# A change to a kernel

A Trainium2 kernel in raw Bass. Each change is traced through the code before it is run; then its result is given, and at the end why.

## The inputs

From the reference program:

~~~python
kernel_name = 'mk_decoder_postln_d2_seqx_r4_aec3b8'
~~~

The reference program's inputs, by name, type and shape:

~~~text
x: float32 [32, 128, 256]
ctx_1024: float32 [32, 128, 256]
mask_BxS2_bk0: bool [32, 128]
L0_attn_a_param: float32 [256]
L0_attn_w_in: float32 [8, 32, 32]
L0_attn_b_in: float32 [8, 32]
L0_attn_w_a: float32 [8, 32, 32]
L0_attn_b_a: float32 [8, 32]
L0_xattn_Wq: float32 [256, 256]
L0_xattn_Wk: float32 [256, 256]
L0_xattn_Wv: float32 [256, 256]
L0_ffn_wg: float32 [256, 8]
L0_ffn_w1: float32 [8, 256, 1024]
L0_ffn_b1: float32 [8, 1024]
L0_ffn_w2: float32 [8, 1024, 256]
L0_ffn_b2: float32 [8, 256]
L1_attn_wq: float32 [256, 2, 128]
L1_attn_wk: float32 [256, 2, 128]
L1_attn_wv: float32 [256, 2, 128]
L1_attn_wo: float32 [2, 128, 256]
L1_xattn_Wq: float32 [256, 256]
L1_xattn_bq: float32 [256]
L1_xattn_Wk: float32 [256, 256]
L1_xattn_bk: float32 [256]
L1_xattn_Wv: float32 [256, 256]
L1_xattn_bv: float32 [256]
L1_xattn_Wo: float32 [256, 256]
L1_xattn_bo: float32 [256]
L1_ffn_hasher_w: float32 [32, 256]
L1_ffn_keys: float32 [64, 32]
L1_ffn_values_down: float32 [64, 256, 32]
L1_ffn_values_up: float32 [64, 32, 256]
L1_ffn_scale: float32 [1]
~~~

## The kernel

This version passes the check below. Parts that the changes do not touch are left out, as marked.

~~~python
from contextlib import ExitStack
import numpy as np
import concourse.bass as bass
from concourse import mybir
F32 = mybir.dt.float32
BF16 = mybir.dt.bfloat16
F32R = mybir.dt.float32r
I32 = mybir.dt.int32
U8 = mybir.dt.uint8
ALU = mybir.AluOpType
ACT = mybir.ActivationFunctionType
AX = mybir.AxisListType.X
P = 128
B, S, D = 32, 128, 256
NC_ = D // P
UB = 2
T = UB * S
# ... lines 18 to 27 left out
NH, HD = 16, 16
# ... lines 29 to 73 left out
    at, parts, where = 0, [], {}
# ... lines 75 to 79 left out
class Arena:
    def __init__(self, nc, start, tile, size):
        self.nc, self.start, self.tile, self.size, self.at = nc, start, tile, size, 0
    def reset(self, at=0):
        self.at = at
    def take(self, shape, rounded=None):
        n = int(np.prod(shape[1:]))
        if rounded:
            self.at = -(-self.at // 8) * 8
        assert self.at + n <= self.size, (self.at + n, self.size)
        self.at += n
        if rounded:
            return self.view(rounded, self.at - n, shape)
        return self.shaped(self.tile[:, self.at - n:self.at], shape)
    def view(self, name, at, shape):
        n = int(np.prod(shape[1:]))
        tile = self.nc.alloc_sbuf_tensor_at(name, [P, n], F32R, offset=self.start + 4 * at)
        return self.shaped(tile[:, :], shape)
# ... lines 98 to 107 left out
        self.fixed = isinstance(i, int)
# ... lines 109 to 116 left out
    def back(self, k):
        return Unit(self.i, self.c - k, self.m)
# ... lines 119 to 131 left out
def done(eng, sem, u, per=1):
    if u.fixed and u.n < 0:
        return
    eng.wait_ge(sem, (u.n + 1) * per)
# ... lines 136 to 143 left out
def decoder(nc, a, where, out):
    ctx = ExitStack()
    with ctx:
# ... lines 147 to 149 left out
        def sem(name):
            in_use.append(nc.alloc_semaphore(name))
            return in_use[-1]
# ... lines 153 to 155 left out
        def bank(k):
            return psum[:, k, :]
# ... lines 158 to 178 left out
        w = {n: arena_w.take([P, NC_, D]) for n in
             ("L0_xattn_Wq", "L0_xattn_Wk", "L0_xattn_Wv", "L1_attn_wq", "L1_attn_wk", "L1_attn_wv",
# ... lines 181 to 198 left out
        ARENA_X, ARENA_Y = 23040, 14464
        arena_x = Arena(nc, -(-nc.sbuf_base // 32) * 32, sb("arena_x", [P, ARENA_X]), ARENA_X)
        arena_y = Arena(nc, -(-nc.sbuf_base // 32) * 32, sb("arena_y", [P, ARENA_Y]), ARENA_Y)
# ... lines 202 to 221 left out
        at = 0
# ... lines 223 to 229 left out
        for g, name in enumerate(("L0_attn_w_in", "L0_attn_w_a")):
# ... lines 231 to 239 left out
        for name in ("L1_attn_wq", "L1_attn_wk", "L1_attn_wv"):
# ... lines 241 to 255 left out
        def add(engine, part):
            phases[engine].append(part)
        def run_layer():
            with nc.Block() as block:
                @block.sync
                def _(eng):
                    for part in phases["sync"]:
                        part(eng)
                @block.tensor
                def _(eng):
                    for part in phases["tensor"]:
                        part(eng)
                @block.scalar
                def _(eng):
                    for part in phases["scalar"]:
                        part(eng)
                @block.vector
                def _(eng):
                    for part in phases["vector"]:
                        part(eng)
                @block.gpsimd
                def _(eng):
                    for part in phases["gpsimd"]:
                        part(eng)
# ... lines 280 to 398 left out
        def chunks(ap):
            return ap.rearrange("p (c t) -> p c t", c=NC_)
# ... lines 401 to 406 left out
        def low_part(dst, src, high):
            return nc.vector.tensor_tensor(dst, src, high.bitcast(F32), ALU.subtract)
        def matmul_split(dst, left, right, start, stop):
            for k, (a_, b_) in enumerate(((0, 0), (0, 1), (1, 0))):
                ins = nc.tensor.matmul(dst, left[a_], right[b_], start=start and k == 0, stop=stop and k == 2,
                                       skip_group_check=True)
            return ins
# ... lines 414 to 427 left out
        arena_y.reset(12800)
        A["r2"] = arena_y.take([P, UB, D])
        A["sc"] = arena_y.take([P, 2, UB, S])
# ... lines 431 to 473 left out
        def a_tensor(pe):
            pe.wait_ge(s_vec, 1)
            pe.wait_ge(s_mask, 1)
            def project(dst, name, src, par=False):
                for m in range(NC_):
                    for c in range(NC_):
                        ws = w[name][:, c, m::2] if par else w[name][:, c, m * P:(m + 1) * P]
                        ins = nc.tensor.matmul(dst[:, m * T:(m + 1) * T], ws, src[:, c, :],
                                               start=(c == 0), stop=(c == NC_ - 1))
                return ins
            def step(t):
# ... lines 485 to 515 left out
                if u4:
# ... lines 517 to 520 left out
                    project(bank(5), "L0_xattn_Wk", A["cF"][:, u4.p], par=True).then_inc(a_k, 1)
# ... lines 522 to 528 left out
                if u4:
                    done(pe, a_x1F, u4)
                    done(pe, a_qp, u4.back(1), 2)
                    project(bank(4), "L0_xattn_Wq", A["x1F"][:, u4.p], par=True).then_inc(a_q, 1)
# ... lines 533 to 572 left out
        def a_scalar(act):
            act.wait_ge(s_setup, N_DECAY)
            act.wait_ge(a_init, 2)
            def step(t):
# ... lines 577 to 608 left out
                if u6:
                    done(act, aT_x2, u6)
                    done(act, a_logit, u6.back(2))
                    nc.scalar.activation(A["x2F"][:, u6.p], chunks(bank(0)), ACT.Copy).then_inc(a_x2F, 1)
                if u3:
                    done(act, aT_x1, u3)
                    done(act, a_q, u3.back(2))
                    nc.scalar.activation(A["x1F"][:, u3.p], chunks(bank(1)), ACT.Copy).then_inc(a_x1F, 1)
                if u6:
                    done(act, a_logit, u6)
                    nc.scalar.activation(logits[:, bass.ds(u6.n * UB, UB), :],
                                         bank(7)[:, 256:256 + UB * E0].rearrange("p (b e) -> p b e", e=E0),
                                         ACT.Copy).then_inc(a_lg, 1)
                if u4:
                    done(act, a_v, u4)
                    done(act, a_ret, u4.back(2))
                    nc.scalar.activation(A["v"][:, u4.p], seqs(bank(6)), ACT.Copy).then_inc(a_vs, 1)
                if u3:
# ... lines 627 to 629 left out
                    nc.scalar.activation(A["cF"][:, u3.p], chunks(bank(3)), ACT.Copy).then_inc(a_cF, 1)
                if u0:
                    done(act, aT_x, u0)
                    done(act, a_r1, u0.back(2))
                    nc.scalar.activation(A["xF"][:, u0.p], chunks(bank(2)), ACT.Copy).then_inc(a_xF, 1)
# ... lines 635 to 773 left out
        arena_y.reset(10240)
        KV["cF"] = arena_y.take([P, 4, NC_, T])
# ... lines 776 to 780 left out
        def r_vector(dve):
# ... lines 782 to 801 left out
            assert k[0] == RV_GAP
# ... lines 803 to 829 left out
            for part in range(R_PARTS):
                at = slice(part * n, (part + 1) * n)
# ... lines 832 to 837 left out
                first = (part * n) % B
# ... lines 839 to 854 left out
            nc.tensor.matmul(bank(0), table("before"), oh, start=True, stop=True)
            nc.tensor.matmul(bank(1), table("ones"), oh, start=True, stop=True).then_inc(r_rank, 1)
        def r_slot_rows(pe, part):
            pe.wait_ge(r_oh, 2 * (part + 1))
            n = KB // R_PARTS
            for k in range(part * n, (part + 1) * n):
                ins = nc.tensor.matmul(bank(6)[:, 0:NB + 1], R["lane_oh"][:, k, :], R["block_id"][:, k, :],
                                       start=(k == 0), stop=(k == KB - 1))
            if part == R_PARTS - 1:
# ... lines 864 to 890 left out
        def kv_scalar(act):
            def step(u):
                done(act, kv_p, u)
                landed4(act, kv_st, u.back(4))
                nc.scalar.activation(KV["kv"][:, u.c % 4, 0], bank(2 + 2 * u.p), ACT.Copy).then_inc(kv_s, 1)
                nc.scalar.activation(KV["kv"][:, u.c % 4, 1], bank(3 + 2 * u.p), ACT.Copy).then_inc(kv_s, 1)
# ... lines 897 to 922 left out
        arena_y.reset()
# ... lines 924 to 930 left out
        M["w"] = arena_y.take([P, 2, 2, WN])
        M["w_high"] = arena_y.view("m_w_high", 0, [P, 2, 2, WN])
        M["w1_low"] = arena_y.take([P, 2, WN], "m_w1_low")
        M["w2_low"] = arena_x.take([P, 2, WN], "m_w2_low")
        M["piece"] = arena_y.take([P, WN // 4], "m_piece")
# ... lines 936 to 1014 left out
        def m_scalar(act):
            def step(t):
# ... lines 1017 to 1033 left out
                if u0:
                    done(act, m_T, u0)
                    done(act, m_hp, u0.back(2), HC)
                    for c in range(NC_):
                        nc.scalar.activation(M["xF"][:, u0.p, 0, c, :], bank(c), ACT.Copy).then_inc(m_xh, 1)
            pipelined(act, TILES, 1, step, unroll=4, peel=4)
        M_BEFORE = 4
        def split_piece(dve, v, which, k):
# ... lines 1042 to 1046 left out
            nc.vector.tensor_copy(M["piece"], M["w"][:, buf, which, at]).then_inc(m_wa, 1)
            dve.wait_ge(m_wa, n + 1)
            low_part(low, M["w"][:, buf, which, at], M["piece"]).then_inc(m_wb, 1)
            dve.wait_ge(m_wb, n + 1)
            nc.vector.tensor_copy(M["w_high"][:, buf, which, at], M["piece"].bitcast(F32)).then_inc(m_ws, 1)
        def m_vector(dve):
            def step(t):
                u = t.at(1, TILES)
                if u:
                    v = u.back(-2)
                    more = not (v.fixed and v.n >= TILES)
                    if u.c % 2 == 0:
                        done(dve, m_hs, u.back(3), HC)
                        nc.vector.tensor_scalar(b1_e[:, (u.c // 2) % 2, :],
                                                vec[:, bass.ds(u.div(2) * HC + V_B1, HC)], 0.0, None,
                                                ALU.add).then_inc(m_b1, 1)
                    for m in range(HC):
                        if m == 0:
                            done(dve, m_yp, u.back(1))
                        dve.wait_ge(m_hh, u.n * HC + (m + 1))
                        low_part(M["h"][:, 1, m, :], M["hr"][:, m % 4, :], M["h"][:, 0, m, :]).then_inc(m_hl, 1)
                        if more and m % 2 == 1:
                            if m == 1:
                                dve.wait_ge(m_w[(v.c // 2) % 2], (v.div(4) + 1) * 32)
                            split_piece(dve, v, u.c % 2, m // 2)
                u0 = t.at(0, TILES)
                if u0:
                    done(dve, m_hp, u0.back(2), HC)
                    for c in range(NC_):
                        dve.wait_ge(m_xh, u0.n * NC_ + (c + 1))
                        low_part(M["xF"][:, u0.p, 1, c, :], bank(c), M["xF"][:, u0.p, 0, c, :]).then_inc(m_xF, 1)
                if u:
                    done(dve, m_yp, u)
                    landed(dve, m_st, u.back(2))
                    for k in range(2):
                        nc.vector.tensor_tensor(M["y"][:, u.p, 2 * k:2 * k + 2, :], seqs(bank(6 + k)),
                                                b2_b[:, bass.ds(u.div(2), 1), :].broadcast_to([P, 2, D]),
                                                ALU.add).then_inc(m_y, 1)
            for k in range(M_BEFORE, 2 * PIECES):
                split_piece(dve, Unit(0, 0), k // PIECES, k % PIECES)
            pipelined(dve, TILES, 1, step, unroll=4, peel=4)
        add("sync", m_sync)
        add("gpsimd", m_gpsimd)
        add("tensor", m_tensor)
        add("scalar", m_scalar)
        add("vector", m_vector)
        def m_end(sp):
            for k in range(2):
                sp.wait_ge(m_st[k], 16 * (TILES // 2))
        add("sync", m_end)
        run_layer()
        arena_y.reset()
        C = {}
        for n in ("x2", "v", "x4"):
# ... lines 1101 to 1107 stand in the diff
        C["t2k"] = arena_y.take([P, H1, T])
        C["e"] = arena_y.take([P, 2, UB * H1, S])
        C["pT"] = arena_y.take([P, UB * H1, S])
        C["oF"] = arena_y.take([P, H1, T])
        C["r"] = arena_y.take([P, UB, D])
        C["r4"] = arena_y.take([P, UB, D])
        C["mx"] = arena_y.take([P, UB * H1])
        C["sum"] = arena_y.take([P, 2, UB * H1])
        C["less"] = arena_y.take([P, UB * H1])
        C["rec"] = arena_y.take([P, UB * H1])
        c_idx_t = sb("c_idx_t", [P, 2, TOP0, UB], I32)
        C_st3, C_st4 = sb("C_st3", [P, UB, 12]), sb("C_st4", [P, UB, 12])
# ... lines 1120 to 1125 stand in the diff
            sem("c_" + n) for n in ("qt", "qr", "kt", "kr", "mx", "sub", "sum", "p", "r4"))
        ln3 = [sem("ln3_" + n) for n in ("st", "ag", "rs", "out")]
        ln4 = [sem("ln4_" + n) for n in ("st", "ag", "rs", "out")]
        c_x3, c_x4 = ln3[3], ln4[3]
        C_LAG = 5
        KV_REST = UNITS - KV_FIRST
        arena_x.reset(9216)
        KV["cF_rest"] = arena_x.take([P, KV_REST, NC_, T])
        arena_x.reset(13312)
        KV["kv_rest"] = arena_x.take([P, 4, 2, NC_ * T])
        kr_in, kr_st = [sem(f"kr_in_{k}") for k in range(KV_REST)], [sem(f"kr_st_{k}") for k in range(4)]
        kr_p, kr_s = sem("kr_p"), sem("kr_s")
        def kv_rest_load(sp, k):
            sp.dma_start(KV["cF_rest"][:, k].rearrange("p c t -> p (c t)"),
                         cF_d[KV_FIRST + k]).then_inc(kr_in[k], 16)
        def kv_rest_tensor(pe):
            for k in range(KV_REST):
                pe.wait_ge(kr_in[k], 16)
                done(pe, kr_s, Unit(0, k - 2), 2)
                project_features(bank(4 + 2 * (k % 2)), "L1_xattn_Wk", KV["cF_rest"][:, k])
                project_rows(bank(5 + 2 * (k % 2)), "L1_xattn_Wv", KV["cF_rest"][:, k]).then_inc(kr_p, 1)
            pe.wait_ge(kr_s, 2 * KV_REST)
        def kv_rest_scalar(act):
            for k in range(KV_REST):
                act.wait_ge(kr_p, k + 1)
                landed4(act, kr_st, Unit(0, k - 4, 4))
                for j in range(2):
                    nc.scalar.activation(KV["kv_rest"][:, k % 4, j], bank(4 + 2 * (k % 2) + j),
                                         ACT.Copy).then_inc(kr_s, 1)
                act.wait_ge(kr_s, 2 * (k + 1))
                act.dma_start(kv_d[KV_FIRST + k], KV["kv_rest"][:, k % 4]).then_inc(kr_st[k % 4], 16)
        def c_sync(sp):
            def step(t):
                if t.fixed and t.n < 2:
                    for k in ((0, 1), range(2, KV_REST))[t.n]:
                        kv_rest_load(sp, k)
                u = t.at(0, UNITS)
                if u:
                    done(sp, c_mix, u.back(2), 2)
                    sp.dma_start(C["x2"][:, u.p], x2_u[u.n]).then_inc(c_in[u.p], 16)
                u = t.at(5, UNITS)
                if u:
                    done(sp, c_x4, u)
                    sp.dma_start(x4_u[u.n], C["x4"][:, u.p]).then_inc(c_st[u.p], 16)
                if t.fixed and t.n == 0:
                    sp.dma_start(X["mask_u8"], a["mask"].rearrange("(a b) s -> a (b s)", a=1)
                                 .broadcast_to([P, B * S])).then_inc(x_mask_in, 16)
                if t.fixed and t.n == UNITS:
                    for k in range(4):
                        sp.wait_ge(kr_st[k], 16 * ((KV_REST + 3 - k) // 4))
                    for k in range(E_EARLY):
                        e_load(sp, Unit(0, k, 4))
            pipelined(sp, UNITS, C_LAG, step, unroll=4)
        def ln_shift(dve, u, stats, sems):
            done(dve, sems[0], u, 2)
            done(dve, sems[2], u.back(1), 2)
            nc.vector.tensor_scalar(stats[:, :, 9:10], stats[:, :, 7:8], LN_EPS, None, ALU.add)
            nc.vector.tensor_scalar(stats[:, :, 10:11], stats[:, :, 6:7], -1.0, None, ALU.mult).then_inc(sems[1], 1)
        def root_and_shift(pool, u, stats, sems):
            done(pool, sems[1], u)
            done(pool, sems[3], u.back(1))
            nc.gpsimd.tensor_tensor(stats[:, :, 8:9], stats[:, :, 9:10], minus_half[:, :, :], ALU.pow).then_inc(sems[2], 1)
            pool.wait_ge(sems[2], u.n * 2 + 1)
            nc.gpsimd.tensor_tensor(stats[:, :, 11:12], stats[:, :, 10:11], stats[:, :, 8:9],
                                    ALU.mult).then_inc(sems[2], 1)
        def ln_result(act, u, src, dst, stats, sems):
            done(act, sems[2], u, 2)
            for b in range(UB):
                ins = nc.scalar.activation(dst[:, b, :], src[:, b, :], ACT.Identity, scale=stats[:, b, 8:9],
                                           bias=stats[:, b, 11:12])
            ins.then_inc(sems[3], 1)
        def c_gpsimd(pool):
            def rope_sum(u, dst, t2, s_t, s_r):
                done(pool, s_t, u)
                nc.gpsimd.tensor_tensor(dst[0:64], dst[0:64], t2[0:64], ALU.add).then_inc(s_r, 1)
            def step(t):
                u, u0, u1, u4 = t.at(0, UNITS), t.at(1, UNITS), t.at(2, UNITS), t.at(5, UNITS)
                if u4:
                    root_and_shift(pool, u4, C_st4, ln4)
                if u:
                    landed(pool, c_y, u.back(2), 4)
                    nc.gpsimd.tensor_copy(c_idx_t[:, u.p], slot_g[:, :, bass.ds(u.n * UB, UB)]).then_inc(c_idx, 1)
                    done(pool, c_idx, u)
                    carry(pool, 2)
                    done(pool, c_mix, u.back(2), 2)
                    carry(pool, 3)
                    for k in range(TOP0):
                        for b in range(UB):
                            nc.gpsimd.indirect_dma_start(
                                out=C["y"][:, u.p, k, b, :], out_offset=None, in_=y_d,
                                in_offset=bass.IndirectOffsetOnAxis(ap=c_idx_t[:, u.p, k, b:b + 1], axis=0),
                                ).then_inc(c_y[u.p], 16)
                if u0:
                    root_and_shift(pool, u0, C_st3, ln3)
                if u1:
                    rope_sum(u1, C["q"][:, u1.p], C["t2q"], c_qt, c_qr)
                    rope_sum(u1, C["k"], C["t2k"], c_kt, c_kr)
                if t.fixed and t.n == UNITS + 3:
                    e_prepare(pool, Unit(0, 0, 4))
            pipelined(pool, UNITS, C_LAG, step, unroll=4)
        def heads(ap):
            return ap.rearrange("p (n s) -> p n s", s=S)
        def c_tensor(pe):
            kv_rest_tensor(pe)
            def project(u, k, name, s_out, read):
                for r in read:
# ... lines 1232 to 1245 stand in the diff
                    done(pe, c_pTs, u3.back(1))
                    for n in range(UB * H1):
# ... lines 1248 to 1255 stand in the diff
                    done(pe, c_q2, u2)
                    done(pe, c_k2, u2)
                    done(pe, c_ex, u2.back(1))
                    nc.tensor.matmul(bank(4), ident_bf[:, :],
                                     causal_bf[:, None, :].broadcast_to([P, UB * H1, S]), start=True, stop=False,
                                     skip_group_check=True)
                    for b in range(UB):
                        for h in range(H1):
                            n = b * H1 + h
                            ins = nc.tensor.matmul(bank(4)[:, n * S:(n + 1) * S],
                                                   C["q"][:, u2.p, h, b * S:(b + 1) * S],
                                                   C["k"][:, h, b * S:(b + 1) * S], start=False,
                                                   stop=(n == UB * H1 - 1), skip_group_check=True)
                    ins.then_inc(c_S, 1)
# ... lines 1270 to 1276 stand in the diff
                    done(pe, c_os, u3.back(1))
                    for b in range(UB):
                        for h in range(H1):
                            ins = nc.tensor.matmul(bank(6)[:, h * T + b * S:h * T + (b + 1) * S],
                                                   C["v"][:, u3.p, b, h * P:(h + 1) * P],
                                                   C["pT"][:, b * H1 + h, :], start=True, stop=True)
                    ins.then_inc(c_o, 1)
                if u1:
# ... lines 1285 to 1292 stand in the diff
                    done(pe, c_os, u3)
                    for b in range(UB):
                        for h in range(H1):
                            ins = nc.tensor.matmul(bank(7)[:, b * D:(b + 1) * D], C["oF"][:, h, b * S:(b + 1) * S],
                                                   w["L1_attn_wo"][:, h, :], start=(h == 0), stop=(h == H1 - 1))
                    ins.then_inc(c_wo, 1)
                if t.fixed and t.n == UNITS + 2:
                    e_query(pe, Unit(0, 0, 4), 1)
            pipelined(pe, UNITS, C_LAG, step, unroll=4)
        def c_scalar(act):
            kv_rest_scalar(act)
            def step(t):
                u0, u1, u2, u3, u4 = (t.at(k, UNITS) for k in (1, 2, 3, 4, 5))
# ... lines 1306 to 1312 stand in the diff
                    nc.scalar.activation(C["pT"], heads(bank(5)), ACT.Copy).then_inc(c_pTs, 1)
                if u4:
                    landed(act, c_st, u4.back(2))
                    ln_result(act, u4, C["r4"], C["x4"][:, u4.p], C_st4, ln4)
                if u1:
                    done(act, c_q, u1)
                    done(act, c_S, u1.back(2))
                    nc.scalar.activation(C["q"][64:P, u1.p], bank(1)[64:P, :].rearrange("p (h t) -> p h t", h=H1),
                                         ACT.Copy).then_inc(c_q2, 1)
                if u3:
                    done(act, c_o, u3)
                    done(act, c_wo, u3.back(1))
                    nc.scalar.activation(C["oF"], chunks(bank(6)), ACT.Copy).then_inc(c_os, 1)
                if u2:
                    done(act, c_sub, u2)
                    done(act, c_pT, u2.back(2))
                    done(act, c_sum, u2.back(2))
                    for n in range(UB * H1):
                        ins = nc.scalar.activation(C["e"][:, u2.p, n, :], heads(bank(4))[:, n, :], ACT.Exp,
                                                   scale=1.0 / P, bias=C["less"][:, n:n + 1],
                                                   accum_out=C["sum"][:, u2.p, n:n + 1])
                    ins.then_inc(c_ex, 1)
                if t.fixed and t.n == UNITS + 2:
                    e_take_turned(act, Unit(0, 0, 4), 0)
                if u1:
                    done(act, c_k, u1)
                    done(act, c_S, u1.back(1))
                    nc.scalar.activation(C["k"][64:P], bank(2)[64:P, :].rearrange("p (h t) -> p h t", h=H1),
                                         ACT.Copy).then_inc(c_k2, 1)
                if u0:
                    done(act, c_r4, u0.back(4))
                    ln_result(act, u0, C["r"], C["x3"][:, u0.c % 4], C_st3, ln3)
                if u2:
                    done(act, c_sum, u2)
                    for n in range(UB * H1):
                        ins = nc.scalar.activation(C["e"][:, u2.p, n, :], C["e"][:, u2.p, n, :], ACT.Copy,
                                                   scale=C["rec"][:, n:n + 1])
                    ins.then_inc(c_p, 1)
                if u1:
                    done(act, c_v, u1)
                    done(act, c_o, u1.back(2))
                    nc.scalar.activation(C["v"][:, u1.p], seqs(bank(3)), ACT.Copy).then_inc(c_vs, 1)
                if t.fixed and t.n == UNITS + 2:
                    e_take_query(act, Unit(0, 0, 4), 1)
                if t.fixed and t.n == UNITS + 3:
                    e_keys(act, Unit(0, 0, 4))
            pipelined(act, UNITS, C_LAG, step, unroll=4)
        def c_vector(dve):
            def rope_products(src, dst, t2, s_t):
                s3 = heads(src)
                d3, t3 = heads(dst.rearrange("p h t -> p (h t)")), heads(t2.rearrange("p h t -> p (h t)"))
                def tb(name, lo, hi):
                    return table(name)[lo:hi, None, :].broadcast_to([hi - lo, UB * H1, S])
# ... lines 1366 to 1371 stand in the diff
                        C["r"][:, b, :], C["y"][:, u.p, k, b, :], gates[:, k, bass.ds(u.n * UB + b, 1)],
                        C["x2"][:, u.p, b, :] if k == 0 else C["r"][:, b, :], ALU.mult, ALU.add)
                ins.then_inc(c_mix, 1)
            def step(t):
                u0, u1, u2, u4 = (t.at(k, UNITS) for k in (1, 2, 3, 5))
                if u4:
                    done(dve, c_wo, u4)
                    done(dve, c_x4, u4.back(1))
                    nc.vector.tensor_tensor(C["r4"], seqs(bank(7)), C["x3"][:, u4.c % 4], ALU.add).then_inc(c_r4, 1)
                    done(dve, c_r4, u4)
# ... lines 1382 to 1387 stand in the diff
                    done(dve, c_x3, u0.back(1))
                    mix(u0, 0)
                    dve.wait_ge(c_mix, u0.n * 2 + 1)
                    mix(u0, 1)
                    dve.wait_ge(c_mix, u0.n * 2 + 2)
                    ln_bn(dve, u0, C["r"], C_st3, ln3)
                    ln_moments(dve, u0, C_st3, ln3, cell=1)
                    ln_shift(dve, u0, C_st3, ln3)
                if u1:
                    done(dve, c_q, u1)
                    done(dve, c_S, u1.back(2))
                    done(dve, c_qr, u1.back(1))
                    rope_products(bank(1), C["q"][:, u1.p], C["t2q"], c_qt)
                if u2:
                    done(dve, c_S, u2)
                    nc.vector.tensor_reduce(C["mx"], heads(bank(4)), AX, ALU.max, negate=True).then_inc(c_mx, 1)
                    done(dve, c_mx, u2)
                    done(dve, c_ex, u2.back(1))
                    nc.vector.tensor_scalar(C["less"], C["mx"], 1.0 / P, None, ALU.mult).then_inc(c_sub, 1)
                if u1:
                    done(dve, c_k, u1)
                    done(dve, c_S, u1.back(1))
                    done(dve, c_kr, u1.back(1))
                    rope_products(bank(2), C["k"], C["t2k"], c_kt)
                if u2:
                    done(dve, c_ex, u2)
                    done(dve, c_p, u2.back(1))
                    nc.vector.reciprocal(C["rec"], C["sum"][:, u2.p]).then_inc(c_sum, 1)
                if t.fixed and t.n == UNITS + 2:
                    for k in range(4):
                        dve.wait_ge(kr_st[k], 16 * ((KV_REST + 3 - k) // 4))
                    e_constants(dve)
            pipelined(dve, UNITS, C_LAG, step, unroll=4)
        add("sync", c_sync)
        add("gpsimd", c_gpsimd)
        add("tensor", c_tensor)
        add("scalar", c_scalar)
        add("vector", c_vector)
        arena_x.reset()
        VW = 2 * HD
        X = {}
        X["x4"] = arena_x.take([P, 2, UB, D])
        X["kv"] = arena_x.take([P, 2, 2, NC_ * T])
        X["x4F"] = arena_x.take([P, NC_, T])
        X["mask_u8"] = arena_x.take([P, B * S // 4]).bitcast(U8)
        X["q"] = arena_x.take([P, 2, NC_, T])
        X["k"] = arena_x.take([P, 2, 2, NC_ * T])
        X["mask"] = arena_x.take([P, T]).bitcast(BF16).rearrange("p (u t) -> p u t", u=2)
        X["mask_key"] = arena_x.take([P, 2, UB])
        X["mx"] = arena_x.take([P, 2, P])
        X["mT"] = arena_x.take([P, 2, P], "x_less_max")
# ... lines 1439 to 1444 stand in the diff
        X["r"] = arena_x.take([P, UB, D])
        X["rec"] = arena_x.take([P, NC_, S])
        X["half"] = arena_x.take([P, 2, VW])
        x_mask_in, x_mask, x_mkey = sem("x_mask_in"), sem("x_mask"), sem("x_mkey")
        X_st = sb("X_st", [P, UB, 10])
        x_in, x_st = sem2("x_in"), sem2("x_st")
        x_xT, x_q, x_S, x_mxT, x_less, x_pv, x_wo = (
            sem("x_" + n) for n in ("xT", "q", "S", "mxT", "less", "pv", "wo"))
        x_xF, x_qs, x_ks, x_ex, x_mT = (
            sem("x_" + n) for n in ("xF", "qs", "ks", "ex", "mT"))
        x_vs, x_mx, x_rec, x_at, x_r, x_xb, x_one = (
            sem("x_" + n) for n in ("vs", "mx", "rec", "at", "r", "xb", "one"))
        ln5 = [sem("ln5_" + n) for n in ("st", "ag", "rs", "out")]
        x_x5 = ln5[3]
        E_LAG, E_TAIL = 4, 2
        def seq_done(eng, s, u, b, per=1, k=None):
            if u.fixed and u.n < 0:
                return
            if b < 0:
                u, b = u.back(1), b + 2
                if u.fixed and u.n < 0:
                    return
            eng.wait_ge(s, u.n * (2 * per) + (b * per + (per if k is None else k)))
        E_EARLY = 2
        def e_load(sp, u):
            done(sp, x_xb, u.back(2))
            done(sp, x_xT, u.back(2))
            landed(sp, c_st, u)
            sp.dma_start(X["x4"][:, u.p], x4_u[u.n]).then_inc(x_in[u.p], 16)
            done(sp, x_ks, u.back(2), 4)
            done(sp, x_vs, u.back(2))
            sp.dma_start(X["kv"][:, u.p], kv_d[u.n]).then_inc(x_in[u.p], 16)
        def e_store(sp, u):
            done(sp, x_x5, u)
            sp.dma_start(x5_u[u.n], X["x5"][:, u.p]).then_inc(x_st[u.p], 16)
        def e_sync(sp):
            def step(t):
                u = t.at(0, UNITS)
                if u and not (u.fixed and u.n < E_EARLY):
                    e_load(sp, u)
                if t.fixed and t.n == 1:
                    for k in range(2):
                        sp.wait_ge(c_st[k], 16 * per_parity)
                    d_weights(sp)
                u = t.at(4, UNITS)
                if u:
                    e_store(sp, u)
                if t.fixed and t.n == UNITS - 1:
                    d_load(sp, Unit(0, 0, 4))
                    d_load(sp, Unit(0, 1, 4))
            pipelined(sp, UNITS, E_LAG, step, unroll=4, peel=4, tail=E_TAIL)
            e_store(sp, Unit(0, UNITS - 2, 4))
            for part, per in ((x_ks, 4), (x_vs, 1), (x_q, 1), (x_mask, 1), (x_xb, 1)):
                sp.wait_ge(part, UNITS * per)
# ... lines 1499 to 1534 left out
        def e_take_turned(act, u, k):
            done(act, x_xT, u)
            done(act, x_q, u.back(1))
            nc.scalar.activation(X["x4F"], chunks(bank(k)), ACT.Copy).then_inc(x_xF, 1)
# ... lines 1539 to 1544 left out
        def e_keys(act, u):
            landed(act, x_in, u, 2)
            seq_done(act, x_less, u.back(2), 1, 2)
            for par, name in enumerate(("even_heads", "odd_heads")):
# ... lines 1549 to 1556 left out
        D0, D1 = Unit(0, 0, 4), Unit(0, 1, 4)
        def e_tensor(pe):
            for part in (c_os, c_ex, c_pTs):
                pe.wait_ge(part, UNITS)
            pe.wait_ge(x_one, 6)
            def scores(u, b):
                seq_done(pe, x_mT, u, b - 1)
                for quad in range(4):
                    row = slice(32 * quad, 32 * quad + 1)
                    nc.tensor.matmul(bank(quad), mask_one[row, :],
                                     X["mask"][row, u.p, None, b * S:(b + 1) * S].broadcast_to([1, 4, S]),
                                     start=True, stop=False, skip_group_check=True)
                for c in range(NC_):
                    for quad in range(4):
                        rows = slice(32 * quad, 32 * quad + 32)
                        ins = nc.tensor.matmul(bank(quad)[:, c * 2 * S:(c + 1) * 2 * S],
                                               X["q"][rows, u.p, c, b * S:(b + 1) * S],
                                               X["k"][rows, u.p, :, c * T + b * S:c * T + (b + 1) * S],
                                               start=False, stop=(c == 1), skip_group_check=True)
                ins.then_inc(x_S, 1)
            def turn_max(u, b):
                seq_done(pe, x_mx, u, b)
                nc.tensor.transpose(bank(0)[:, 0:P], X["mx"][:, b, :], ident).then_inc(x_mxT, 1)
            def keys_first(u, b, half):
                seq_done(pe, x_mT, u, b)
                seq_done(pe, x_ex, u, b, 2, 1) if half else seq_done(pe, x_ex, u, b - 1, 2)
                for j in range(4):
                    for quad in (2 * half, 2 * half + 1):
                        rows = slice(32 * quad, 32 * quad + 32)
                        nc.tensor.matmul(bank(4 + quad % 2)[:, j * S:(j + 1) * S], X["pick"][rows, j, :],
                                         X["mT"][rows, b, :], start=(j == 0), stop=False, skip_group_check=True)
                for j in range(4):
                    c, par = divmod(j, 2)
                    for quad in (2 * half, 2 * half + 1):
                        rows = slice(32 * quad, 32 * quad + 32)
                        ins = nc.tensor.matmul(bank(4 + quad % 2)[:, j * S:(j + 1) * S],
                                               X["k"][rows, u.p, par, c * T + b * S:c * T + (b + 1) * S],
                                               X["q"][rows, u.p, c, b * S:(b + 1) * S],
                                               start=False, stop=(j == 3), skip_group_check=True)
                ins.then_inc(x_less, 1)
            def values(u, b):
                seq_done(pe, x_ex, u, b, 2)
                seq_done(pe, x_at, u, b - 1)
                for c in range(NC_):
                    for par in range(2):
                        for kind in range(2):
                            for quad in range(4):
                                at = (4 * quad + 2 * c + par) * S
                                left = (X["v"][:, u.p, b, 8 * c + 2 * quad + par, :], X["half"][:, par, :])[kind]
                                ins = nc.tensor.matmul(
                                    bank(7)[32 * quad:32 * quad + 32, (kind * NC_ + c) * S:(kind * NC_ + c + 1) * S],
                                    left, X["eT"][:, b, at:at + S],
                                    start=(c == par == kind == 0), stop=(c == par == kind == 1), skip_group_check=True)
                ins.then_inc(x_pv, 1)
# ... lines 1611 to 1617 stand in the diff
                    done(pe, x_ks, u1, 4)
                    done(pe, x_mask, u1)
                    scores(u1, 0)
                if u3:
                    if u1:
                        done(pe, x_qs, u1)
                    else:
                        done(pe, d_hF, D0)
                    e_output(pe, u3)
                if u2:
                    keys_first(u2, 1, 0)
                    if not u1:
                        seq_done(pe, x_mx, u2, 1)
                        d_similar(pe, D0)
                    done(pe, x_vs, u2)
                    values(u2, 0)
                if u1:
                    turn_max(u1, 0)
                if u2 and not u1:
                    seq_done(pe, x_mT, u2, 1)
                    d_turn(pe, D1, 0)
                if u2:
                    keys_first(u2, 1, 1)
                if u2 and not u1:
                    d_hash(pe, D1, 1)
                if u1:
                    scores(u1, 1)
                if u0 and not (u0.fixed and u0.n == 0):
                    done(pe, x_r, u0.back(3))
                    done(pe, x_qs, u0.back(1))
                    e_turn(pe, u0, 6)
                if u1 and not u0:
                    done(pe, x_r, u3)
                    done(pe, x_qs, u1)
                    d_turn(pe, D0, 6)
                if u1:
                    keys_first(u1, 0, 0)
                if u2:
                    values(u2, 1)
                if u2 and not u1:
                    d_weights_turn(pe, D0)
                    d_similar(pe, D1)
                if u1:
                    turn_max(u1, 1)
                if u0 and not (u0.fixed and u0.n == 0):
                    e_query(pe, u0, 6)
                if u1 and not u0:
                    d_hash(pe, D0, 6)
                if u1:
                    keys_first(u1, 0, 1)
            pipelined(pe, UNITS, E_LAG, step, unroll=4, peel=4, tail=E_TAIL)
        def e_scalar(act):
            def exps(u, b, half):
# ... lines 1671 to 1675 left out
            def less_rows(u, b):
                seq_done(act, x_mxT, u, b)
                seq_done(act, x_less, u.back(1), b, 2)
                nc.scalar.activation(X["mT"][:, b, :], bank(0)[:, 0:P], ACT.Copy).then_inc(x_mT, 1)
# ... lines 1680 to 1802 left out
        arena_y.reset()
# ... lines 1804 to 1806 left out
        K["v"] = arena_y.take([P, 2, VN])
        K["v_high"] = arena_y.view("d_v_high", 0, [P, 2, VN])
        K["vd_low"] = arena_y.take([P, VN], "d_vd_low")
        K["piece"] = arena_y.take([P, VN // SL], "d_piece")
        K["th"] = arena_y.take([P, 2, 2, T])
# ... lines 1812 to 1828 left out
        assert arena_x.at <= 4608
        arena_x.reset(4608)
        K["gP"] = arena_x.take([P, 4, 2, 2 * T], "d_g_parts")
        assert arena_x.at <= 4608 + 4356
# ... lines 1833 to 1853 left out
        def d_split(dve, which, k):
# ... lines 1855 to 1860 left out
            low_part((K["vd_low"], K["vu_low"])[which][:, at], K["v"][:, which, at], K["piece"]).then_inc(d_vb, 1)
# ... lines 1862 to 1938 left out
        def d_tensor(pe):
# ... lines 1940 to 1942 left out
            def up(u, s):
# ... lines 1944 to 1948 left out
                for k in range(2):
                    for b in range(UB):
                        at = k * T + b * S
                        ins = matmul_split(bank(6 + u.p)[:, b * D:(b + 1) * D],
                                           [K["gP"][:, s % 4, part, at:at + S] for part in range(2)],
# ... lines 1954 to 1956 left out
            def step(t):
                u0, u1, u2, u3 = (t.at(k, UNITS) for k in range(4))
                for s in range(SL):
                    if u2:
# ... lines 1961 to 1965 left out
                        for k in range(2):
                            j = 2 * s + k
                            for c in range(NC_):
                                ins = matmul_split(bank(2 + s % 4)[:, k * T:(k + 1) * T],
                                                   [x[:, c, j * P:(j + 1) * P] for x in down],
                                                   [K["x5P"][:, u2.p, part, c, :] for part in range(2)],
# ... lines 1972 to 1990 left out
        def d_take_turned(act, u, k):
# ... lines 1992 to 1994 left out
            nc.scalar.activation(K["x5F"][:, u.p], chunks(bank(k)), ACT.Copy).then_inc(d_xF, 1)
        def d_take_hash(act, u, k):
            done(act, d_h, u)
            done(act, d_sim, u.back(1))
            nc.scalar.activation(K["hF"], bank(k)[0:PD, 0:T], ACT.Copy).then_inc(d_hF, 1)
        def d_take_similar(act, u):
            done(act, d_sim, u)
            done(act, d_top, u.back(1), N_TOP)
            nc.scalar.activation(K["sim"], bank(1)[:, T:T + UB * NE1].rearrange("p (b e) -> p b e", b=UB),
                                 ACT.Copy).then_inc(d_sims, 1)
# ... lines 2005 to 2007 left out
        def d_high_x5(act, u):
            done(act, d_xF, u)
            slice_done(act, d_z, u.back(2), SL - 1)
            nc.scalar.activation(K["x5P"][:, u.p, 0], K["x5F"][:, u.p], ACT.Copy).then_inc(d_xh, 1)
        def d_take_weights(act, u):
            done(act, d_wTp, u)
            done(act, d_wst, u.back(1), 32)
            nc.scalar.activation(K["wT"], bank(1)[:, T + S:T + 2 * S], ACT.Copy).then_inc(d_wT, 1)
        def d_scalar(act):
            def high(u, s):
                slice_done(act, d_g, u, s)
                slice_done(act, d_up, u, s - 4)
                nc.scalar.activation(K["gP"][:, s % 4, 0], K["g"][:, s % 2], ACT.Copy).then_inc(d_gh, 1)
# ... lines 2021 to 2046 left out
        def choose(dve, u, part):
            steps = [0, 5, 9][part:part + 1]
# ... lines 2049 to 2055 left out
            if part == 0:
# ... lines 2057 to 2070 left out
            if part == 1:
# ... lines 2072 to 2082 left out
            if part == 2:
# ... lines 2084 to 2095 left out
            assert steps[0] == (5, 9, N_TOP)[part], steps
        def d_low_x5(dve, u):
            done(dve, d_xh, u)
            low_part(K["x5P"][:, u.p, 1], K["x5F"][:, u.p], K["x5P"][:, u.p, 0]).then_inc(d_xl, 1)
# ... lines 2100 to 2160 left out
~~~

## The check

Each version is built for the chip and then run in the instruction-level simulator with its race detector on. The run must end, and the outputs must be finite and agree with the reference within bounds. A version can fail by a data race, a semaphore race, a deadlock, NaN or inf, wrong values, a read of memory that it has not written, or a refusal by the build. The simulator fills memory that was never written with NaN and refuses most reads of bytes that still belong to an earlier tile. The race detector takes semaphore waits and drains, with what follows from them, as order. Queue order serves between TensorE's matmuls and transposes, except in the row-tile case below; on another engine it does not order a compute instruction's write after an earlier compute instruction's read, whatever the distance. It also counts as data races, when nothing orders them, two engines on one PSUM bank and 32-partition quadrant, reads included; two matmuls from different row tiles of one tiling mode into one bank and quadrant; and two Pool instructions in which different Q7 cores both read or both write the same 16 partitions, the cores being counted from each operand's start partition. A wait on an engine's compute instruction covers its earlier compute instructions. Most reads of SBUF or PSUM bytes last written under another tensor's name are refused, padding included.

## Change 1, to the kernel above

~~~diff
--- before.py
+++ after.py
@@ -1101,7 +1101,7 @@
             C[n] = arena_y.take([P, 2, UB, D])
         C["x3"] = arena_y.take([P, 4, UB, D])
         C["y"] = arena_y.take([P, 2, TOP0, UB, D])
-        C["x3F"] = arena_y.take([P, NC_, T])
+        C["x3P"] = arena_y.take([P, 2, NC_, T], "c_x3_parts")
         C["q"] = arena_y.take([P, 2, H1, T])
         C["k"] = arena_y.take([P, H1, T])
         C["t2q"] = arena_y.take([P, H1, T])
@@ -1120,6 +1120,7 @@
         c_in, c_y, c_st = sem2("c_in"), sem2("c_y"), sem2("c_st")
         c_idx, c_mix, c_x3T, c_q, c_k, c_v, c_S, c_pT, c_o, c_wo = (
             sem("c_" + n) for n in ("idx", "mix", "x3T", "q", "k", "v", "S", "pT", "o", "wo"))
+        c_x3l, c_wh, c_wl = sem("c_x3l"), sem("c_wh"), sem("c_wl")
         c_x3F, c_q2, c_k2, c_vs, c_ex, c_pTs, c_os = (
             sem("c_" + n) for n in ("x3F", "q2", "k2", "vs", "ex", "pTs", "os"))
         c_qt, c_qr, c_kt, c_kr, c_mx, c_sub, c_sum, c_p, c_r4 = (
@@ -1232,14 +1233,15 @@
                     done(pe, r, u.back(1))
                 for h in range(H1):
                     for c in range(NC_):
-                        ins = nc.tensor.matmul(bank(k)[:, h * T:(h + 1) * T], w[name][:, c, h * P:(h + 1) * P],
-                                               C["x3F"][:, c, :], start=(c == 0), stop=(c == NC_ - 1))
+                        ins = matmul_split(bank(k)[:, h * T:(h + 1) * T],
+                                           [C["w"][:, name, part, c, h * P:(h + 1) * P] for part in range(2)],
+                                           [C["x3P"][:, part, c, :] for part in range(2)], c == 0, c == NC_ - 1)
                 ins.then_inc(s_out, 1)
             def step(t):
                 u1, u2, u3 = (t.at(k, UNITS) for k in (2, 3, 4))
                 if u1:
                     done(pe, c_x3, u1)
-                    done(pe, c_x3F, u1.back(1))
+                    done(pe, c_x3l, u1.back(1))
                     to_feature(bank(0), C["x3"][:, u1.c % 4]).then_inc(c_x3T, 1)
                 if u3:
                     done(pe, c_p, u3)
@@ -1248,8 +1250,10 @@
                         ins = nc.tensor.transpose(bank(5)[:, n * S:(n + 1) * S], C["e"][:, u3.p, n, :], ident)
                     ins.then_inc(c_pT, 1)
                 if u1:
-                    done(pe, c_x3F, u1)
-                    project(u1, 1, "L1_attn_wq", c_q, (c_qt, c_q2))
+                    if t.fixed and t.n == 2:
+                        pe.wait_ge(c_wl, 3)
+                    done(pe, c_x3l, u1)
+                    project(u1, 1, 0, c_q, (c_qt, c_q2))
                 if u2:
                     done(pe, c_qr, u2)
                     done(pe, c_kr, u2)
@@ -1270,7 +1274,7 @@
                 if t.fixed and t.n == UNITS + 2:
                     e_turn(pe, Unit(0, 0, 4), 0)
                 if u1:
-                    project(u1, 2, "L1_attn_wk", c_k, (c_kt, c_k2))
+                    project(u1, 2, 1, c_k, (c_kt, c_k2))
                 if u3:
                     done(pe, c_pTs, u3)
                     done(pe, c_vs, u3)
@@ -1285,8 +1289,10 @@
                     done(pe, c_vs, u1.back(1))
                     for b in range(UB):
                         for c in range(NC_):
-                            ins = nc.tensor.matmul(bank(3)[:, b * D:(b + 1) * D], C["x3F"][:, c, b * S:(b + 1) * S],
-                                                   w["L1_attn_wv"][:, c, :], start=(c == 0), stop=(c == NC_ - 1))
+                            ins = matmul_split(bank(3)[:, b * D:(b + 1) * D],
+                                               [C["x3P"][:, part, c, b * S:(b + 1) * S] for part in range(2)],
+                                               [C["w"][:, 2, part, c, :] for part in range(2)], b == c == 0,
+                                               c == NC_ - 1)
                     ins.then_inc(c_v, 1)
                 if u3:
                     done(pe, c_r4, u3.back(1))
@@ -1306,7 +1312,7 @@
                 if u1:
                     done(act, c_x3T, u1)
                     done(act, c_v, u1.back(1))
-                    nc.scalar.activation(C["x3F"], chunks(bank(0)), ACT.Copy).then_inc(c_x3F, 1)
+                    nc.scalar.activation(C["x3P"][:, 0], chunks(bank(0)), ACT.Copy).then_inc(c_x3F, 1)
                 if u3:
                     done(act, c_pT, u3)
                     done(act, c_o, u3.back(1))
@@ -1366,6 +1372,11 @@
                 nc.vector.tensor_tensor(d3[0:64], s3[0:64], tb("rope_cos", 0, 64), ALU.mult)
                 nc.vector.tensor_tensor(t3[0:32], s3[32:64], tb("rope_sin", 32, 64), ALU.mult)
                 nc.vector.tensor_tensor(t3[32:64], s3[0:32], tb("rope_sin", 0, 32), ALU.mult).then_inc(s_t, 1)
+            for k, name in enumerate(("L1_attn_wq", "L1_attn_wk", "L1_attn_wv")):
+                nc.vector.tensor_copy(C["w"][:, k, 0], w[name][:, :, :]).then_inc(c_wh, 1)
+            for k, name in enumerate(("L1_attn_wq", "L1_attn_wk", "L1_attn_wv")):
+                dve.wait_ge(c_wh, k + 1)
+                low_part(C["w"][:, k, 1], w[name][:, :, :], C["w"][:, k, 0]).then_inc(c_wl, 1)
             def mix(u, k):
                 for b in range(UB):
                     ins = nc.vector.scalar_tensor_tensor(
@@ -1382,6 +1393,10 @@
                     ln_bn(dve, u4, C["r4"], C_st4, ln4)
                     ln_moments(dve, u4, C_st4, ln4)
                     ln_shift(dve, u4, C_st4, ln4)
+                if u1:
+                    done(dve, c_x3F, u1)
+                    done(dve, c_v, u1.back(1))
+                    low_part(C["x3P"][:, 1], chunks(bank(0)), C["x3P"][:, 0]).then_inc(c_x3l, 1)
                 if u0:
                     landed(dve, c_in, u0)
                     landed(dve, c_y, u0, 4)
@@ -1439,6 +1454,8 @@
         X["pick"] = arena_x.take([P, 4, P], "x_pick")
         X["xb"] = arena_x.take([P, 4, UB, D])
         X["v"] = arena_x.take([P, 2, UB, NH, VW])
+        assert 3 * 2 * NC_ * D <= 2 * NH * S
+        C["w"] = arena_x.view("c_w_parts", -(-arena_x.at // 8) * 8, [P, 3, 2, NC_, D])
         X["eT"] = arena_x.take([P, 2, NH * S])
         X["aF"] = arena_x.take([P, NC_, T])
         X["x5"] = arena_x.take([P, 2, UB, D])
@@ -1611,7 +1628,7 @@
             def step(t):
                 u0, u1, u2, u3 = (t.at(k, UNITS) for k in range(4))
                 if t.fixed and t.n == 1:
-                    for part in (c_x3F, c_qr, c_kr, c_q2, c_k2, c_vs, c_r4):
+                    for part in (c_x3l, c_qr, c_kr, c_q2, c_k2, c_vs, c_r4):
                         pe.wait_ge(part, UNITS)
                 if u1:
                     done(pe, x_qs, u1)
~~~

### Trace

1. Hunks in diff order.
 - `C["x3F"]` [P,2,256] becomes `C["x3P"]` [P,2,NC_,T], under the name "c_x3_parts", in arena_y.
 - New semaphores `c_x3l`, `c_wh`, `c_wl`.
 - `project` uses `matmul_split` over `C["w"]` and `C["x3P"]`, in banks 1 and 2. The turn into bank 0 now waits on `c_x3l`.
 - PE at t.n == 2 waits `c_wl` for 3; the q projection waits `c_x3l`.
 - The k projection passes index 1.
 - The v projection into bank 3 is split, with start only at `b == c == 0`.
 - ACT writes `C["x3P"][:, 0]` from bank 0.
 - DVE, at the head of `c_vector`, makes three rounded copies and three low parts in `C["w"]`.
 - DVE in the u1 step writes `C["x3P"][:, 1]` from bank 0.
 - `C["w"]` is a view in arena_x, laid where `X["eT"]` begins.
 - `e_tensor` waits `c_x3l` in place of `c_x3F`.

2. Does arena_y still hold C? H1 = 2, since `heads` of a 512-column bank has UB*H1 blocks of 128. TOP0 = 2, since `c_y` counts 4 per unit. The elements are x2, v, x4 3072; x3 to 5120; y to 7168; x3P to 8192; q to 9216; k to 9728; t2q to 10240; t2k to 10752; e to 11776; pT to 12288; oF to 12800; r to 13312; r4 to 13824; the small ones to 13844. The limit is 14464, so it fits. 7168 is a multiple of 8, so the rounded take adds no gap.

3. Who owns bank 0? For unit 0 at trip 2, PE transposes x3 and raises `c_x3T` to 1. ACT waits for that, copies, and raises `c_x3F` to 1. DVE waits with `done(dve, c_x3F, u1)`, subtracts, and raises `c_x3l` to 1. At trip 3 PE waits `c_x3l` >= 1 before it overwrites bank 0. The three accesses form a chain, so there is no bank conflict. A wait on `c_x3l` also covers ACT's half, because DVE waited for it.

4. Can x3P be overwritten while it is read? ACT waits `c_v` of the previous unit, and DVE does the same with `done(dve, c_v, u1.back(1))`. The v projection is the last reader in the PE's trip and follows the q and k projections in queue order. For unit 15 the wait is `c_v` >= 15. The reuse is ordered.

5. Does the added DVE wait close a cycle? In trip t it needs ACT's `c_x3F`, which needs PE's turn, which needs `c_x3` from DVE and ACT work of trip t-1. `c_v` of trip t-1 needs rope products that DVE issued in trip t-1. ACT issues the copy ahead of its x4 result. No cycle is found.

6. Are the accumulation flags right? In `project`, `matmul_split` starts only at k == 0 with c == 0. The start for h = 1 clears the bits of the bank after h = 0 is complete, which leaves its data. In bank 3 the start at b = c = 0 clears the bank, and the first write of b = 1 finds clear bits and overwrites, as the Trainium skill states in "PSUM — Partial Sum Buffer". With b = 1 and start False, the sums come out whole. The low-by-low product is dropped, a tiny term.

7. Are the weight parts ready? `c_wh` reaches 1, 2, 3, and low part k waits k + 1. PE waits `c_wl` >= 3 at the fixed trip 2, before the first projection. The readers are ordered behind the writers. What remains is who else holds these bytes.

8. Where is `C["w"]`? In arena_x from 0: x4 1024; kv to 3072; x4F to 3584; mask_u8 to 4608 (4096/4 = 1024); q to 5632; k to 7680; mask to 7936; mask_key to 7940; mx to 8196; mT is aligned to 8200 and ends at 8456; pick to 8968; xb to 11016; v 2*2*16*32 = 2048 to 13064. 13064 is a multiple of 8, so the view starts there. Its size is 3*2*2*256 = 3072, so it covers [13064, 16136). eT covers [13064, 17160), so the assert 3072 <= 4096 holds; it compares only against eT.

9. What else uses arena_x during the C block? `arena_x.reset(13312)` and `KV["kv_rest"] = arena_x.take([P, 4, 2, NC_ * T])` give 4096 elements, [13312, 17408). Slot 0 is [13312, 14336), slot 1 reaches 15360 and slot 2 reaches 16384. The view covers slots 0 and 1 whole and most of slot 2. In `C["w"]`, q high is 13064 to 14088, q low starts 512 elements into its 1024, and wk and wv follow up to 16136.

10. Is kv_rest alive then? `c_scalar` opens with `kv_rest_scalar(act)`. For k = 0 it waits `kr_p` >= 1 and writes `KV["kv_rest"][:, 0, j]` from banks 4 and 5, then issues the store after `kr_s` >= 2. `c_vector` in the same Block opens with the three `tensor_copy` into `C["w"][:, k, 0]`, and none of them waits. The low parts wait only on `c_wh`, which DVE itself raises.

11. Does anything order the two from the other side? ACT's wait on `kr_p` leads to PE, whose waits are `kr_in` and `kr_s`; `kr_in` leads to SP's load. No DVE semaphore is in that chain. PE's `c_wl` wait comes at trip 2, after `kv_rest_tensor`. DVE's own wait on `kr_st` stands at `t.n == UNITS + 2`, before `e_constants`, far after the copies. ACT's write of slot 0 and DVE's write of [13312, 14088) are therefore unordered writes to the same bytes, on every schedule.

12. What would follow in time? DVE most likely writes at once, ACT overwrites after a load and projections, and at trip 2 PE would read weight bytes last written under the arena's name. That is a refused read or a wrong value, but it comes after the conflicting ACT write. The kr_st store could also read DVE's bytes.

13. Is the later eT use safe? PE must finish its `C["w"]` reads before eT is written. The `e_tensor` waits and the later exp chain follow PE's last projection in queue order; the body of `exps` is left out. It does not change the result.

14. Weighing: bank 0 sharing, x3P reuse, flags and space close. The overlap of `C["w"]` with `KV["kv_rest"]` stays open. The forecast is a data race between DVE's weight copies (and low parts) and ACT's kv_rest writes, met at the head of the C block. A stale-name read by PE at trip 2 ranks second.

Verdict before the run: it fails with a data race (chance of passing: 3 in 100).

### Result

The version failed with a data race.

~~~text
RaceCondition: Single-core race (core 0)
WRITE(arena_x) without proper synchronization with prior op READ(c_w_parts_6472) which is DVE instruction #906, but this WRITE is only synchronized with DVE instructions through #902.
Prior Instruction I-16104 : DVE TensorTensor wait:S[c_wh]>=1 out=[dt.float32r@c_w_parts_6472_set+512:[[3072, 128], [1, 512]]] in=[dt.float32@arena_w_set+4984:[[10104, 128], [1, 512]], dt.float32@c_w_parts_6472_set:[[3072, 128], [1, 512]]] op=AluOpType.subtract  update:S[c_wl]++1
Current Instruction I-14164 : ACT Activation wait:S[kr_p]>=1 out=[dt.float32@arena_x_set+13312:[[23040, 128], [1, 512]]] in=[dt.float32@psum_set+2048:[[4096, 128], [1, 512]], 0, 1, 0] func=ActivationFunctionType.Copy  update:S[kr_s]++1
~~~

## Trying a fix

Step 11 found this fault. The prior operation is DVE's low part #906, reading `c_w_parts` as laid at 13064; the current one is ACT's slot 0 write at `arena_x` 13312, synchronized only through #902. DVE must start after every kv_rest store has landed, which `kr_st` shows.

~~~diff
--- before.py
+++ after.py
@@ -1373,4 +1373,6 @@
                 nc.vector.tensor_tensor(t3[0:32], s3[32:64], tb("rope_sin", 32, 64), ALU.mult)
                 nc.vector.tensor_tensor(t3[32:64], s3[0:32], tb("rope_sin", 0, 32), ALU.mult).then_inc(s_t, 1)
+            for k in range(4):
+                dve.wait_ge(kr_st[k], 16 * ((KV_REST + 3 - k) // 4))
             for k, name in enumerate(("L1_attn_wq", "L1_attn_wk", "L1_attn_wv")):
                 nc.vector.tensor_copy(C["w"][:, k, 0], w[name][:, :, :]).then_inc(c_wh, 1)
~~~

The full `kr_st` counts follow ACT's writes, PE's reads and SP's loads, so they also cover the tail of `KV["cF_rest"]` should it pass 13064. SP issues those loads in trips 0 and 1, before any `c_mix` wait, and none of the chain needs DVE, so no deadlock is expected. No space changes. What remains is the left-out code: another holder of these bytes, or the later `X["eT"]` writes, which likely follow PE's last projection. Chance of passing: 84 in 100.

The patched version passed the check.

The run confirms the wait as a cure; the patched version was not run on a chip. For `KV["kv_rest"]` alone, "after every kv_rest store has landed" asks for more than is needed, since slot 3, [16384, 17408), lies past the view's end. The wait on `kr_st[3]` is not thereby spare. The value of `KV_REST` is in left-out lines; if it is 8, the last piece of `KV["cF_rest"]` is [12800, 13312), which meets the view from 13064, and the count of slot 3, which takes that unit's store, is the one that orders PE's reads of it before DVE's copies. The wait gives up DVE starting beside the kv_rest phase. Placing the view clear of [13312, 17408), of `KV["cF_rest"]` and of every other tenant alive then would also mend it. That `X["eT"]` writes follow PE's reads was a guess.

## Why change 1 failed

Two engines' accesses to the same bytes need a semaphore between them when one writes; the check and the Trainium skill's "The Big Picture" say so. Before the change the projections read `w`, outside arena_x, and DVE waited for `kr_st` ahead of `e_constants`. The new assert compares only with `X["eT"]`. On a chip, weight parts or kv rows could be overwritten before use (not run).

The trace in hindsight. The forecast before the run was right. Steps 9 to 11 decided it. Step 9 is false in "q high is 13064 to 14088": that range is both parts of wq, with q high in [13064, 13576) and q low in [13576, 14088). The overlap stands. The printed pair is DVE's read against ACT's write, while step 11 named "unordered writes"; those overlap too, and step 14 already included the low parts.

Step 5 is false in "needs rope products that DVE issued in trip t-1": `done(pe, r, u.back(1))` asks for the earlier unit's products, issued in trip t-2. What trip t-1 does need from DVE is `c_x3l`. The absence of a cycle stands, as the patched version ran.

Step 12's refused read is a guess that no run tested; in the patched version DVE writes after ACT. Step 13 rested on the left-out body of `exps`. The passing run supports the conclusions of steps 2 to 7 in the simulator.

To carry over. When a new buffer is placed by address in a shared arena, list every tenant alive in the Block that uses it, including those placed by another `reset`, and compare ranges in elements; an assert against one later tenant's size proves nothing about these. Where ranges meet, order whichever tenant comes second behind the last use of the one before it, or move the buffer.
